# A change to a kernel

A Trainium2 kernel in raw Bass. Each change is traced through the code before it is run; then its result is given, and at the end why.

## The inputs

From the reference program:

~~~python
kernel_name = 'mk_conv_seq_d1_conv_nhwc768_a81cee'
_drawn_inputs = setup_inputs
def setup_inputs(seed: int = 0):
    np.random.seed(seed)
    _w = jnp.asarray
    def _rec_inputs():
        import jax
        import jax.numpy as jnp
        _gk = jax.random.key(seed)
        x = -4.65e-05 + 0.9999 * jax.random.normal(jax.random.fold_in(_gk, 1), (4, 128, 128, 768), jnp.float32)
        return x
    x = _rec_inputs()
    def _L0_conv_setup():
        import jax, jax.numpy as jnp
        import numpy as np
        B, H, W, C = (4, 128, 128, 768)
        NUM_BLOCKS = 8
        BLOCK = C // NUM_BLOCKS
        HSF = 1
        SCALE = 0.02
        LAMBD = 0.01
        HARD_FRAC = 1.0
        def softshrink(v, lambd):
            return jnp.where(v > lambd, v - lambd, jnp.where(v < -lambd, v + lambd, 0.0))
        key = jax.random.key(seed)
        ks = jax.random.split(key, 5)
        return {'x': jax.random.normal(ks[0], (B, H, W, C), dtype=jnp.float32), 'w1': SCALE * jax.random.normal(ks[1], (2, NUM_BLOCKS, BLOCK, BLOCK * HSF), dtype=jnp.float32), 'b1': SCALE * jax.random.normal(ks[2], (2, NUM_BLOCKS, BLOCK * HSF), dtype=jnp.float32), 'w2': SCALE * jax.random.normal(ks[3], (2, NUM_BLOCKS, BLOCK * HSF, BLOCK), dtype=jnp.float32), 'b2': SCALE * jax.random.normal(ks[4], (2, NUM_BLOCKS, BLOCK), dtype=jnp.float32)}
    _L0_conv_all = _L0_conv_setup()
    _L0_conv_in = {k: v for k, v in _L0_conv_all.items() if k in ('w1', 'b1', 'w2', 'b2', )}
    del _L0_conv_all
    return {
        "x": x,
        "L0_conv_w1": _L0_conv_in["w1"],
        "L0_conv_b1": _L0_conv_in["b1"],
        "L0_conv_w2": _L0_conv_in["w2"],
        "L0_conv_b2": _L0_conv_in["b2"],
    }
def setup_inputs(seed=0):
    import zlib
    import numpy as np
    out = dict(_drawn_inputs(seed))
    spreads = {}
    factors = {'L0_conv_b1': 8.0}
    for name, (base, spread) in spreads.items():
        noise = np.random.default_rng([zlib.crc32(name.encode()), seed]).standard_normal(out[name].shape)
        drawn = base * np.exp(spread * noise) if base else spread * noise
        out[name] = jnp.asarray(drawn.astype(out[name].dtype))
    for name, factor in factors.items():
        out[name] = (out[name] * factor).astype(out[name].dtype)
    return out
~~~

## The kernel

This version passes the check below.

~~~python
from contextlib import ExitStack
import concourse.bass as bass
from concourse import mybir
ACT = mybir.ActivationFunctionType
ALU = mybir.AluOpType
F32 = mybir.dt.float32
F32R = mybir.dt.float32r
B, H, W, C = 4, 128, 128, 768
NB = 8
CB = C // NB
LAMBD = 0.01
HC = H // 2 + 1
HS = H // 2 - 1
KW = W // 2 + 1
PAIRS = 2
STEPS = B * NB // PAIRS
CG = 4
NG = CB // CG
KU = 3
NU = 1 + (KW - 2) // KU
HG = 5
NF = HC // HG
STORE_AFTER = (3, 6, 9, 12)
LOADS = 4
STORES = 2 * len(STORE_AFTER)
WEIGHT_DMAS = 5
COLS = {}
_at = 0
for _name, _n in (("fwd_w", W), ("fwd_h", 2 * HC), ("inv_h", H), ("inv_w_even", W), ("inv_w_odd", W),
                  ("merge_even", H), ("merge_odd", H)):
    COLS[_name] = (_at, _at + _n)
    _at += _n
TABLE = _at
def transform_table():
    import numpy as np
    def cos(a, b):
        k = np.outer(a, b) % 128
        v = np.cos(2 * np.pi * k / 128)
        v[(k == 32) | (k == 96)] = 0.0
        return v
    def sin(a, b):
        return cos(a, b) * 0 + np.where(np.outer(a, b) % 64 == 0, 0.0, np.sin(2 * np.pi * (np.outer(a, b) % 128) / 128))
    n = np.arange(128)
    kw = np.arange(1, 64)
    kh = np.concatenate([np.arange(0, 65), -np.arange(1, 64)])
    fwd_w = np.zeros((128, 128))
    fwd_w[:, 0] = 1.0
    fwd_w[:, 1] = 1.0 - 2.0 * (n % 2)
    fwd_w[:, 2::2] = cos(n, kw)
    fwd_w[:, 3::2] = -sin(n, kw)
    half = np.arange(0, 65)
    fwd_h = np.concatenate([cos(n, half), sin(n, half)], 1)
    inv_h = np.concatenate([cos(kh, half), sin(kh, kw)], 1)
    inv_even = np.zeros((128, 128))
    inv_even[0] = 1.0
    inv_even[1] = 1.0 - 2.0 * (n % 2)
    inv_even[2::2] = 2.0 * cos(kw, n)
    inv_even[3::2] = -2.0 * sin(kw, n)
    inv_odd = np.zeros((128, 128))
    inv_odd[0] = -1.0
    inv_odd[1] = -(1.0 - 2.0 * (n % 2))
    inv_odd[2::2] = -2.0 * sin(kw, n)
    inv_odd[3::2] = -2.0 * cos(kw, n)
    flip = (kh[:, None] == -kh[None, :]) | ((kh[:, None] + kh[None, :]) == 128)
    eye = np.eye(128)
    merge_even = (eye + flip) / 2
    merge_odd = (eye - flip) / 2
    return np.concatenate([fwd_w / 128, fwd_h, inv_h, inv_even / 128, inv_odd / 128,
                           merge_even, merge_odd], 1).astype(np.float32)
def build(nc, x, w1, b1, w2, b2, table, out):
    with ExitStack() as ctx:
        def sb(name, shape, dt=F32):
            return ctx.enter_context(nc.sbuf_tensor(name, shape, dt))
        def sem(name):
            return ctx.enter_context(nc.semaphore(name))
        tab = sb("tab", [128, TABLE])
        xs = [sb(f"x{p}", [W, H, CB]) for p in range(PAIRS)]
        ydg = sb("ydg", [128, 128, CB])
        w1s = sb("w1s", [CB, 2, CB])
        w1n = sb("w1n", [CB, CB])
        b1s = sb("b1s", [CB, 2])
        w2r = sb("w2r", [CB + 1, 2, CB])
        w2i = sb("w2i", [CB, 2, CB])
        pcopy = [sb(f"pcopy{j}", [CB, KU, 2 * HC]) for j in range(2)]
        z = [sb(f"z{j}", [CB, 2, KU, H]) for j in range(2)]
        hid = [sb(f"hid{j}", [CB + 1, 2, KU, H]) for j in range(2)]
        clamped = [sb(f"clamped{j}", [128, KU, 2 * CB]) for j in range(2)]
        edge = sb("edge", [128, 2, 2, CB])
        vcopy = [sb(f"vcopy{j}", [W, HG, CB]) for j in range(3)]
        ps = ctx.enter_context(nc.psum_tensor("ps", [128, 8, 512], F32))
        table_loaded = sem("table_loaded")
        ones_set = sem("ones_set")
        x_loaded = [sem(f"x_loaded{p}") for p in range(PAIRS)]
        stored = [sem(f"stored{p}") for p in range(PAIRS)]
        weights_loaded = sem("weights_loaded")
        weights_ready = sem("weights_ready")
        line_done = sem("line_done")
        line_act = sem("line_act")
        line_dve = sem("line_dve")
        p_done = sem("p_done")
        q_done = sem("q_done")
        p_copied = sem("p_copied")
        z_ready = sem("z_ready")
        mix1r_done = sem("mix1r_done")
        mix1i_done = sem("mix1i_done")
        hid_ready = sem("hid_ready")
        mix2_done = sem("mix2_done")
        clamp_done = sem("clamp_done")
        shrunk = sem("shrunk")
        merge_done = sem("merge_done")
        merged = sem("merged")
        u_done = sem("u_done")
        v_done = sem("v_done")
        v_copied = sem("v_copied")
        plus_ready = sem("plus_ready")
        minus_ready = sem("minus_ready")
        y_ready = sem("y_ready")
        def mat(name):
            a, b = COLS[name]
            return tab[:, a:b]
        P_BANK, Q_BANK, O_BANK, M_BANK, E_BANK = 0, 1, 2, 4, 7
        def line_bank(stage, g):
            return (g + 2) % 8 if stage == 0 else g % 8
        def line_psum(bank):
            return ps[:, bank, :].rearrange("p (c k) -> p k c", c=CG)
        def odd_rows(g):
            return max(HG * g, 1), min(HG * g + HG, H // 2)
        def mirror(t, a, b):
            return t[:, H - a:H - b:-1, :]
        with nc.Block() as block:
            @block.sync
            def _(sp):
                sp.dma_start(tab[:], table).then_inc(table_loaded, 16)
                def load_x(n, b, p):
                    src = x[bass.ds(b, 1), :, :, bass.ds(n * CB, CB)].rearrange("o h w c -> (o w) h c")
                    for i in range(LOADS):
                        rows = slice(i * H // LOADS, (i + 1) * H // LOADS)
                        sp.dma_start(xs[p][:, rows, :], src[:, rows, :]).then_inc(x_loaded[p], 16)
                def load_weights(n):
                    one = bass.ds(n, 1)
                    sp.dma_start(w1s[:], w1[:, one].rearrange("r o i j -> (o i) r j")).then_inc(weights_loaded, 16)
                    sp.dma_start(b1s[:], b1[:, one].rearrange("r o (i z) -> (o i) r z", z=1)).then_inc(weights_loaded, 16)
                    sp.dma_start(w2r[0:CB], w2[:, one].rearrange("r o i j -> (o i) r j")).then_inc(weights_loaded, 16)
                    sp.dma_start(w2r[CB:CB + 1], b2[:, one].rearrange("r o j -> o r j")).then_inc(weights_loaded, 16)
                    sp.dma_start(w2i[:, 1, :], w2[0:1, one].rearrange("r o i j -> (r o i) j")).then_inc(weights_loaded, 16)
                with nc.allow_non_contiguous_dma(reason="biases, one element per partition"):
                    load_x(0, 0, 0)
                    load_weights(0)
                    load_x(0, 1, 1)
                    def step(t, last):
                        for p in range(PAIRS):
                            q = t * PAIRS + p
                            if p == PAIRS - 1 and not last:
                                sp.wait_ge(mix2_done, NU * q + NU)
                                load_weights((q + 1) // B)
                            b = q % B
                            dst = out[bass.ds(b, 1), :, :, bass.ds(q // B * CB, CB)].rearrange("o h w c -> (o w) h c")
                            a = 0
                            for g in STORE_AFTER:
                                e = HG * (g + 1)
                                sp.wait_ge(y_ready, NF * q + NF + g + 1)
                                sp.dma_start(dst[:, a:e, :], xs[p][:, a:e, :]).then_inc(stored[p], 16)
                                lo, hi = H - min(e, H // 2) + 1, H - max(a, 1) + 1
                                sp.dma_start(dst[:, lo:hi, :], xs[p][:, lo:hi, :]).then_inc(stored[p], 16)
                                a = e
                            sp.wait_ge(stored[p], (t + 1) * 16 * STORES)
                            if not last:
                                load_x((q + PAIRS) // B, (q + PAIRS) % B, p)
                    with sp.Fori(0, STEPS - 1) as t:
                        step(t, False)
                    step(STEPS - 1, True)
            @block.tensor
            def _(pe):
                def lines(q, t, p, stage):
                    src = xs[p] if stage == 0 else ydg
                    rhs = mat("fwd_w") if stage == 0 else mat("inv_h")
                    for g in range(NG):
                        bank = line_bank(stage, g)
                        if g >= 8:
                            freed = line_dve if g % 2 else line_act
                            pe.wait_ge(freed, NG * q + stage * NG // 2 + (g - 8) // 2 + 1)
                        elif stage == 0 and g % 2 == 0:
                            pe.wait_ge(y_ready, NF * q + NF - 4 + g // 2 + 1)
                        for j in range(CG):
                            mm = pe.matmul(ps[:, bank, j * 128:(j + 1) * 128], src[:, :, g * CG + j], rhs,
                                           start=True, stop=True)
                        mm.then_inc(line_done, 1)
                def lines_moved(q, stage):
                    n = NG * q + (stage + 1) * NG // 2
                    pe.wait_ge(line_act, n)
                    pe.wait_ge(line_dve, n)
                def fwd_h(q, v):
                    if v:
                        pe.wait_ge(z_ready, NU * q + v)
                    for part in range(2 if v else 1):
                        for k in range(KU if v else 2):
                            idx = 2 * (1 + KU * (v - 1) + k) + part if v else k
                            mm = pe.matmul(ps[0:CB, part, k * 2 * HC:(k + 1) * 2 * HC], ydg[:, idx, :], mat("fwd_h"),
                                           start=True, stop=True)
                        mm.then_inc((p_done, q_done)[part], 1)
                def mix1(q, v):
                    pe.wait_ge(z_ready, NU * q + v + 1)
                    if v:
                        pe.wait_ge(hid_ready, NU * q + v)
                    n = (KU if v else 2)
                    zr, zi = z[v % 2][:, 0, 0:n, :], z[v % 2][:, 1, 0:n, :]
                    o = [ps[0:CB, O_BANK + i, 0:n * H] for i in range(2)]
                    pe.matmul(o[0], w1s[:, 0, :], zr, start=True, stop=False)
                    pe.matmul(o[0], w1n[:], zi, start=False, stop=True).then_inc(mix1r_done, 1)
                    pe.matmul(o[1], w1s[:, 0, :], zi, start=True, stop=False)
                    pe.matmul(o[1], w1s[:, 1, :], zr, start=False, stop=True).then_inc(mix1i_done, 1)
                def mix2(q, v):
                    pe.wait_ge(hid_ready, NU * q + v + 1)
                    if v:
                        pe.wait_ge(shrunk, NU * q + v)
                    for k in range(KU if v else 2):
                        o = ps[:, M_BANK + k, 0:2 * CB]
                        pe.matmul(o, hid[v % 2][:, 0, k, :], w2r[:].rearrange("p r c -> p (r c)"),
                                  start=True, stop=False)
                        mm = pe.matmul(o, hid[v % 2][0:CB, 1, k, :], w2i[:].rearrange("p r c -> p (r c)"),
                                       start=False, stop=True)
                    mm.then_inc(mix2_done, 1)
                def merge(q):
                    pe.wait_ge(shrunk, NU * q + 1)
                    o = ps[:, E_BANK, 0:2 * CB].rearrange("p (k c) -> p k c", k=2)
                    pe.matmul(o, mat("merge_even"), edge[:, :, 0, :], start=True, stop=False)
                    pe.matmul(o, mat("merge_odd"), edge[:, :, 1, :], start=False, stop=True).then_inc(merge_done, 1)
                def rows(q, g):
                    bank = 2 * (g % 4)
                    if g >= 4:
                        pe.wait_ge(y_ready, NF * q + NF + g - 3)
                    a, b = odd_rows(g)
                    pe.matmul(ps[:, bank + 1, 0:(b - a) * CB], mat("inv_w_odd"),
                              ydg[:, HC + a - 1:HC + b - 1, :].rearrange("p h c -> p (h c)"),
                              start=True, stop=True).then_inc(v_done, 1)
                    pe.matmul(ps[:, bank, 0:HG * CB], mat("inv_w_even"),
                              ydg[:, HG * g:HG * g + HG, :].rearrange("p h c -> p (h c)"),
                              start=True, stop=True).then_inc(u_done, 1)
                pe.wait_ge(table_loaded, 16)
                pe.wait_ge(ones_set, 2)
                with pe.Fori(0, STEPS) as t:
                    for p in range(PAIRS):
                        q = t * PAIRS + p
                        pe.wait_ge(x_loaded[p], (t + 1) * 16 * LOADS)
                        lines(q, t, p, 0)
                        lines_moved(q, 0)
                        if p == 0:
                            pe.wait_ge(weights_ready, t + 1)
                        for v in range(NU + 2):
                            if v < NU:
                                fwd_h(q, v)
                            if 1 <= v <= NU:
                                mix1(q, v - 1)
                            if v >= 2:
                                mix2(q, v - 2)
                            if v == 4:
                                merge(q)
                        pe.wait_ge(shrunk, NU * q + NU)
                        pe.wait_ge(merged, q + 1)
                        lines(q, t, p, 1)
                        lines_moved(q, 1)
                        for g in range(NF):
                            rows(q, g)
            @block.scalar
            def _(act):
                def lines(q, stage):
                    for g in range(0, NG, 2):
                        act.wait_ge(line_done, 2 * NG * q + stage * NG + g + 1)
                        act.copy(ydg[:, :, g * CG:(g + 1) * CG], line_psum(line_bank(stage, g))).then_inc(line_act, 1)
                act.wait_ge(ones_set, 2)
                with act.Fori(0, STEPS) as t:
                    for p in range(PAIRS):
                        q = t * PAIRS + p
                        lines(q, 0)
                        if p == 0:
                            act.wait_ge(weights_loaded, (t + 1) * 16 * WEIGHT_DMAS)
                            act.mul(w1n[:], w1s[:, 1, :], -1.0)
                            act.mul(w2i[:, 0, :], w2r[0:CB, 1, :], -1.0).then_inc(weights_ready, 1)
                        for v in range(NU + 1):
                            if 1 <= v < NU:
                                act.wait_ge(p_done, NU * q + v + 1)
                                if v >= 2:
                                    act.wait_ge(z_ready, NU * q + v - 1)
                                act.copy(pcopy[v % 2][:].rearrange("p k n -> p (k n)"),
                                         ps[0:CB, P_BANK, 0:KU * 2 * HC]).then_inc(p_copied, 1)
                            if v >= 1:
                                u = v - 1
                                n = (KU if u else 2) * H
                                if u >= 2:
                                    act.wait_ge(mix2_done, NU * q + u - 1)
                                for i in range(2):
                                    act.wait_ge((mix1r_done, mix1i_done)[i], NU * q + u + 1)
                                    ins = act.activation(hid[u % 2][0:CB, i].rearrange("p k n -> p (k n)")[:, 0:n],
                                                         ps[0:CB, O_BANK + i, 0:n], ACT.Relu, bias=b1s[:, i:i + 1])
                                ins.then_inc(hid_ready, 1)
                            if v == 5:
                                act.wait_ge(merge_done, q + 1)
                                act.copy(ydg[:, 0:2, :].rearrange("p k c -> p (k c)"),
                                         ps[:, E_BANK, 0:2 * CB]).then_inc(merged, 1)
                        lines(q, 1)
                        for g in range(NF):
                            act.wait_ge(v_done, NF * q + g + 1)
                            if g >= 3:
                                act.wait_ge(y_ready, NF * q + NF + g - 2)
                            a, b = odd_rows(g)
                            act.copy(vcopy[g % 3][:, 0:b - a, :].rearrange("p h c -> p (h c)"),
                                     ps[:, 2 * (g % 4) + 1, 0:(b - a) * CB]).then_inc(v_copied, 1)
            @block.vector
            def _(dve):
                def lines(q, stage):
                    for g in range(1, NG, 2):
                        dve.wait_ge(line_done, 2 * NG * q + stage * NG + g + 1)
                        dve.tensor_copy(ydg[:, :, g * CG:(g + 1) * CG],
                                        line_psum(line_bank(stage, g))).then_inc(line_dve, 1)
                def modes(q, v):
                    zr, zi = z[v % 2][:, 0], z[v % 2][:, 1]
                    if v >= 2:
                        dve.wait_ge(mix1i_done, NU * q + v - 1)
                    if v == 0:
                        dve.wait_ge(p_done, NU * q + 1)
                        pp = ps[0:CB, P_BANK, 0:2 * 2 * HC].rearrange("p (k n) -> p k n", k=2)
                        dve.tensor_copy(zr[:, 0:2, 0:HC], pp[:, :, 0:HC])
                        dve.tensor_copy(zr[:, 0:2, HC:H], pp[:, :, 1:HC - 1])
                        dve.tensor_scalar(zi[:, 0:2, 0:HC], pp[:, :, HC:2 * HC], -1.0, None, ALU.mult)
                        dve.tensor_copy(zi[:, 0:2, HC:H], pp[:, :, HC + 1:2 * HC - 1]).then_inc(z_ready, 1)
                        return
                    pc = pcopy[v % 2]
                    pq = ps[0:CB, Q_BANK, 0:KU * 2 * HC].rearrange("p (k n) -> p k n", k=KU)
                    dve.wait_ge(p_copied, (NU - 1) * q + v)
                    dve.wait_ge(q_done, (NU - 1) * q + v)
                    dve.tensor_tensor(zr[:, :, 0:HC], pq[:, :, HC:2 * HC], pc[:, :, 0:HC], ALU.add)
                    dve.tensor_tensor(zr[:, :, HC:H], pc[:, :, 1:HC - 1], pq[:, :, HC + 1:2 * HC - 1], ALU.subtract)
                    dve.tensor_tensor(zi[:, :, 0:HC], pq[:, :, 0:HC], pc[:, :, HC:2 * HC], ALU.subtract)
                    dve.tensor_tensor(zi[:, :, HC:H], pq[:, :, 1:HC - 1], pc[:, :, HC + 1:2 * HC - 1],
                                      ALU.add).then_inc(z_ready, 1)
                def shrink(q, v):
                    n = KU if v else 2
                    d = ps[:, M_BANK:M_BANK + n, 0:2 * CB]
                    c = clamped[v % 2][:, 0:n, :]
                    if v:
                        lo = 2 * (1 + KU * (v - 1))
                        dst = ydg[:, lo:lo + 2 * KU, :].rearrange("p (k r) c -> p k (r c)", r=2)
                    else:
                        dst = edge[:].rearrange("p k r c -> p k (r c)")
                    dve.wait_ge(mix2_done, NU * q + v + 1)
                    if v >= 2:
                        dve.wait_ge(shrunk, NU * q + v - 1)
                    dve.tensor_scalar(c, d, LAMBD, -LAMBD, ALU.min, ALU.max).then_inc(clamp_done, 1)
                    dve.wait_ge(clamp_done, NU * q + v + 1)
                    dve.tensor_tensor(dst, d, c, ALU.subtract).then_inc(shrunk, 1)
                def finish(q, p, g):
                    a, b = odd_rows(g)
                    xm = mirror(xs[p], a, b)
                    u = ps[:, 2 * (g % 4), 0:HG * CB].rearrange("p (h c) -> p h c", c=CB)
                    dve.wait_ge(v_copied, NF * q + g + 1)
                    dve.tensor_tensor(xm, xm, vcopy[g % 3][:, 0:b - a, :], ALU.subtract).then_inc(minus_ready, 1)
                    xp = xs[p][:, HG * g:HG * g + HG, :]
                    dve.wait_ge(u_done, NF * q + g + 1)
                    dve.wait_ge(plus_ready, NF * q + g + 1)
                    dve.tensor_tensor(xp, u, xp, ALU.add)
                    dve.wait_ge(minus_ready, NF * q + g + 1)
                    dve.tensor_tensor(xm, u[:, a - HG * g:b - HG * g, :], xm, ALU.add).then_inc(y_ready, 1)
                dve.memset(hid[0][CB:CB + 1, 0], 1.0).then_inc(ones_set, 1)
                dve.memset(hid[1][CB:CB + 1, 0], 1.0).then_inc(ones_set, 1)
                dve.memset(clamped[0][0:1, 0, 0:1], 0.0).then_inc(y_ready, NF)
                dve.wait_ge(y_ready, NF)
                with dve.Fori(0, STEPS) as t:
                    for p in range(PAIRS):
                        q = t * PAIRS + p
                        lines(q, 0)
                        for v in range(NU + 2):
                            if v < NU:
                                modes(q, v)
                            if v >= 2:
                                shrink(q, v - 2)
                        lines(q, 1)
                        for g in range(NF):
                            finish(q, p, g)
            @block.gpsimd
            def _(pool):
                with pool.Fori(0, STEPS) as t:
                    for p in range(PAIRS):
                        q = t * PAIRS + p
                        for g in range(NF):
                            a, b = odd_rows(g)
                            xp = xs[p][:, a:b, :]
                            pool.wait_ge(v_copied, NF * q + g + 1)
                            pool.tensor_tensor(xp, xp, vcopy[g % 3][:, 0:b - a, :], ALU.add).then_inc(plus_ready, 1)
def kernel(x, L0_conv_w1, L0_conv_b1, L0_conv_w2, L0_conv_b2):
    import numpy as np
    import concourse.bacc as bacc
    from concourse.bass_utils import run_bass_kernel_spmd
    nc = bacc.Bacc("TRN2", target_bir_lowering=False, num_devices=1)
    arrays = {"x": x, "w1": L0_conv_w1, "b1": L0_conv_b1, "w2": L0_conv_w2, "b2": L0_conv_b2,
              "table": transform_table()}
    arrays = {name: np.ascontiguousarray(a) for name, a in arrays.items()}
    args = [nc.dram_tensor(f"in_{name}", a.shape, mybir.dt.from_np(a.dtype), kind="ExternalInput").ap()
            for name, a in arrays.items()]
    out = nc.dram_tensor("out", (B, H, W, C), F32, kind="ExternalOutput").ap()
    build(nc, *args, out)
    r = run_bass_kernel_spmd(nc, [{f"in_{name}": a for name, a in arrays.items()}], core_ids=[0])
    return r.results[0]["out"]
~~~

## The check

Each version is built for the chip and then run in the instruction-level simulator with its race detector on. The run must end, and the outputs must be finite and agree with the reference within bounds. A version can fail by a data race, a semaphore race, a deadlock, NaN or inf, wrong values, a read of memory that it has not written, or a refusal by the build. The simulator fills memory that was never written with NaN and refuses most reads of bytes that still belong to an earlier tile.

## Change 1, to the kernel above

~~~diff
--- before.py
+++ after.py
@@ -24,6 +24,7 @@
 LOADS = 4
 STORES = 2 * len(STORE_AFTER)
 WEIGHT_DMAS = 5
+LAG1, LAG2 = 2, 3
 COLS = {}
 _at = 0
 for _name, _n in (("fwd_w", W), ("fwd_h", 2 * HC), ("inv_h", H), ("inv_w_even", W), ("inv_w_odd", W),
@@ -77,12 +78,15 @@
         xs = [sb(f"x{p}", [W, H, CB]) for p in range(PAIRS)]
         ydg = sb("ydg", [128, 128, CB])
         w1s = sb("w1s", [CB, 2, CB])
-        w1n = sb("w1n", [CB, CB])
+        w1hi = sb("w1hi", [CB, 3, CB], F32R)
+        w1lo = sb("w1lo", [CB, 3, CB], F32R)
         b1s = sb("b1s", [CB, 2])
         w2r = sb("w2r", [CB + 1, 2, CB])
         w2i = sb("w2i", [CB, 2, CB])
         pcopy = [sb(f"pcopy{j}", [CB, KU, 2 * HC]) for j in range(2)]
         z = [sb(f"z{j}", [CB, 2, KU, H]) for j in range(2)]
+        zhi = [sb(f"zhi{j}", [CB, 2, KU, H], F32R) for j in range(2)]
+        zlo = [sb(f"zlo{j}", [CB, 2, KU, H], F32R) for j in range(2)]
         hid = [sb(f"hid{j}", [CB + 1, 2, KU, H]) for j in range(2)]
         clamped = [sb(f"clamped{j}", [128, KU, 2 * CB]) for j in range(2)]
         edge = sb("edge", [128, 2, 2, CB])
@@ -93,7 +97,8 @@
         x_loaded = [sem(f"x_loaded{p}") for p in range(PAIRS)]
         stored = [sem(f"stored{p}") for p in range(PAIRS)]
         weights_loaded = sem("weights_loaded")
-        weights_ready = sem("weights_ready")
+        w1hi_ready = sem("w1hi_ready")
+        w1lo_ready = sem("w1lo_ready")
         line_done = sem("line_done")
         line_act = sem("line_act")
         line_dve = sem("line_dve")
@@ -101,6 +106,8 @@
         q_done = sem("q_done")
         p_copied = sem("p_copied")
         z_ready = sem("z_ready")
+        zhi_ready = sem("zhi_ready")
+        zlo_ready = sem("zlo_ready")
         mix1r_done = sem("mix1r_done")
         mix1i_done = sem("mix1i_done")
         hid_ready = sem("hid_ready")
@@ -118,7 +125,18 @@
         def mat(name):
             a, b = COLS[name]
             return tab[:, a:b]
-        P_BANK, Q_BANK, O_BANK, M_BANK, E_BANK = 0, 1, 2, 4, 7
+        O_BANK, M_BANK, E_BANK = 4, 6, 0
+        M_STEP = 320
+        mixed = ps[:, M_BANK:M_BANK + 2, :].rearrange("p b n -> p (b n)")[:, 0:3 * M_STEP].rearrange(
+            "p (k n) -> p k n", k=KU)[:, :, 0:2 * CB]
+        def p_bank(v):
+            return 2 * (v % 2)
+        def q_bank(v):
+            return 2 * (v % 2) + 1
+        def count(v):
+            return KU if v else 2
+        def kws(v):
+            return 2 + KU * (v - 1) if v else 0
         def line_bank(stage, g):
             return (g + 2) % 8 if stage == 0 else g % 8
         def line_psum(bank):
@@ -151,7 +169,7 @@
                         for p in range(PAIRS):
                             q = t * PAIRS + p
                             if p == PAIRS - 1 and not last:
-                                sp.wait_ge(mix2_done, NU * q + NU)
+                                sp.wait_ge(mix2_done, KW * q + KW)
                                 load_weights((q + 1) // B)
                             b = q % B
                             dst = out[bass.ds(b, 1), :, :, bass.ds(q // B * CB, CB)].rearrange("o h w c -> (o w) h c")
@@ -190,36 +208,39 @@
                     pe.wait_ge(line_act, n)
                     pe.wait_ge(line_dve, n)
                 def fwd_h(q, v):
-                    if v:
-                        pe.wait_ge(z_ready, NU * q + v)
+                    if v >= 2:
+                        pe.wait_ge(z_ready, NU * q + v - 1)
                     for part in range(2 if v else 1):
-                        for k in range(KU if v else 2):
-                            idx = 2 * (1 + KU * (v - 1) + k) + part if v else k
-                            mm = pe.matmul(ps[0:CB, part, k * 2 * HC:(k + 1) * 2 * HC], ydg[:, idx, :], mat("fwd_h"),
+                        bank = (p_bank, q_bank)[part](v)
+                        for k in range(count(v)):
+                            idx = 2 * (kws(v) + k - 1) + part if v else k
+                            mm = pe.matmul(ps[0:CB, bank, k * 2 * HC:(k + 1) * 2 * HC], ydg[:, idx, :], mat("fwd_h"),
                                            start=True, stop=True)
                         mm.then_inc((p_done, q_done)[part], 1)
                 def mix1(q, v):
-                    pe.wait_ge(z_ready, NU * q + v + 1)
+                    pe.wait_ge(zlo_ready, NU * q + v + 1)
                     if v:
                         pe.wait_ge(hid_ready, NU * q + v)
-                    n = (KU if v else 2)
-                    zr, zi = z[v % 2][:, 0, 0:n, :], z[v % 2][:, 1, 0:n, :]
-                    o = [ps[0:CB, O_BANK + i, 0:n * H] for i in range(2)]
-                    pe.matmul(o[0], w1s[:, 0, :], zr, start=True, stop=False)
-                    pe.matmul(o[0], w1n[:], zi, start=False, stop=True).then_inc(mix1r_done, 1)
-                    pe.matmul(o[1], w1s[:, 0, :], zi, start=True, stop=False)
-                    pe.matmul(o[1], w1s[:, 1, :], zr, start=False, stop=True).then_inc(mix1i_done, 1)
+                    n = count(v)
+                    for i, (terms, done) in enumerate(((((0, 0), (2, 1)), mix1r_done), (((0, 1), (1, 0)), mix1i_done))):
+                        passes = []
+                        for wj, zj in terms:
+                            hi, lo = zhi[v % 2][:, zj, 0:n, :], zlo[v % 2][:, zj, 0:n, :]
+                            passes += [(w1lo[:, wj, :], hi), (w1hi[:, wj, :], lo), (w1hi[:, wj, :], hi)]
+                        for j, (w, m) in enumerate(passes):
+                            mm = pe.matmul(ps[0:CB, O_BANK + i, 0:n * H], w, m, start=(j == 0),
+                                           stop=(j == len(passes) - 1))
+                        mm.then_inc(done, 1)
                 def mix2(q, v):
                     pe.wait_ge(hid_ready, NU * q + v + 1)
                     if v:
                         pe.wait_ge(shrunk, NU * q + v)
-                    for k in range(KU if v else 2):
-                        o = ps[:, M_BANK + k, 0:2 * CB]
+                    for k in range(count(v)):
+                        o = mixed[:, k, :]
                         pe.matmul(o, hid[v % 2][:, 0, k, :], w2r[:].rearrange("p r c -> p (r c)"),
                                   start=True, stop=False)
-                        mm = pe.matmul(o, hid[v % 2][0:CB, 1, k, :], w2i[:].rearrange("p r c -> p (r c)"),
-                                       start=False, stop=True)
-                    mm.then_inc(mix2_done, 1)
+                        pe.matmul(o, hid[v % 2][0:CB, 1, k, :], w2i[:].rearrange("p r c -> p (r c)"),
+                                  start=False, stop=True).then_inc(mix2_done, 1)
                 def merge(q):
                     pe.wait_ge(shrunk, NU * q + 1)
                     o = ps[:, E_BANK, 0:2 * CB].rearrange("p (k c) -> p k c", k=2)
@@ -245,16 +266,16 @@
                         lines(q, t, p, 0)
                         lines_moved(q, 0)
                         if p == 0:
-                            pe.wait_ge(weights_ready, t + 1)
-                        for v in range(NU + 2):
+                            pe.wait_ge(w1hi_ready, t + 1)
+                            pe.wait_ge(w1lo_ready, t + 1)
+                        for v in range(NU + LAG2):
                             if v < NU:
                                 fwd_h(q, v)
-                            if 1 <= v <= NU:
-                                mix1(q, v - 1)
-                            if v >= 2:
-                                mix2(q, v - 2)
-                            if v == 4:
-                                merge(q)
+                            if LAG1 <= v < NU + LAG1:
+                                mix1(q, v - LAG1)
+                            if v >= LAG2:
+                                mix2(q, v - LAG2)
+                        merge(q)
                         pe.wait_ge(shrunk, NU * q + NU)
                         pe.wait_ge(merged, q + 1)
                         lines(q, t, p, 1)
@@ -274,29 +295,34 @@
                         lines(q, 0)
                         if p == 0:
                             act.wait_ge(weights_loaded, (t + 1) * 16 * WEIGHT_DMAS)
-                            act.mul(w1n[:], w1s[:, 1, :], -1.0)
-                            act.mul(w2i[:, 0, :], w2r[0:CB, 1, :], -1.0).then_inc(weights_ready, 1)
-                        for v in range(NU + 1):
+                            act.copy(w1hi[:, 0:2, :], w1s[:])
+                            act.mul(w1hi[:, 2, :], w1s[:, 1, :], -1.0)
+                            act.mul(w2i[:, 0, :], w2r[0:CB, 1, :], -1.0).then_inc(w1hi_ready, 1)
+                        for v in range(NU + LAG1):
                             if 1 <= v < NU:
                                 act.wait_ge(p_done, NU * q + v + 1)
                                 if v >= 2:
                                     act.wait_ge(z_ready, NU * q + v - 1)
                                 act.copy(pcopy[v % 2][:].rearrange("p k n -> p (k n)"),
-                                         ps[0:CB, P_BANK, 0:KU * 2 * HC]).then_inc(p_copied, 1)
-                            if v >= 1:
-                                u = v - 1
-                                n = (KU if u else 2) * H
+                                         ps[0:CB, p_bank(v), 0:KU * 2 * HC]).then_inc(p_copied, 1)
+                            if v < NU:
+                                act.wait_ge(z_ready, NU * q + v + 1)
+                                if v >= 2:
+                                    act.wait_ge(mix1i_done, NU * q + v - 1)
+                                act.copy(zhi[v % 2][:, :, 0:count(v), :], z[v % 2][:, :, 0:count(v), :]).then_inc(zhi_ready, 1)
+                            if v >= LAG1:
+                                u = v - LAG1
+                                n = count(u) * H
                                 if u >= 2:
-                                    act.wait_ge(mix2_done, NU * q + u - 1)
+                                    act.wait_ge(mix2_done, KW * q + kws(u - 1))
                                 for i in range(2):
                                     act.wait_ge((mix1r_done, mix1i_done)[i], NU * q + u + 1)
                                     ins = act.activation(hid[u % 2][0:CB, i].rearrange("p k n -> p (k n)")[:, 0:n],
                                                          ps[0:CB, O_BANK + i, 0:n], ACT.Relu, bias=b1s[:, i:i + 1])
                                 ins.then_inc(hid_ready, 1)
-                            if v == 5:
-                                act.wait_ge(merge_done, q + 1)
-                                act.copy(ydg[:, 0:2, :].rearrange("p k c -> p (k c)"),
-                                         ps[:, E_BANK, 0:2 * CB]).then_inc(merged, 1)
+                        act.wait_ge(merge_done, q + 1)
+                        act.copy(ydg[:, 0:2, :].rearrange("p k c -> p (k c)"),
+                                 ps[:, E_BANK, 0:2 * CB]).then_inc(merged, 1)
                         lines(q, 1)
                         for g in range(NF):
                             act.wait_ge(v_done, NF * q + g + 1)
@@ -315,17 +341,17 @@
                 def modes(q, v):
                     zr, zi = z[v % 2][:, 0], z[v % 2][:, 1]
                     if v >= 2:
-                        dve.wait_ge(mix1i_done, NU * q + v - 1)
+                        dve.wait_ge(zlo_ready, NU * q + v - 1)
                     if v == 0:
                         dve.wait_ge(p_done, NU * q + 1)
-                        pp = ps[0:CB, P_BANK, 0:2 * 2 * HC].rearrange("p (k n) -> p k n", k=2)
+                        pp = ps[0:CB, p_bank(0), 0:2 * 2 * HC].rearrange("p (k n) -> p k n", k=2)
                         dve.tensor_copy(zr[:, 0:2, 0:HC], pp[:, :, 0:HC])
                         dve.tensor_copy(zr[:, 0:2, HC:H], pp[:, :, 1:HC - 1])
                         dve.tensor_scalar(zi[:, 0:2, 0:HC], pp[:, :, HC:2 * HC], -1.0, None, ALU.mult)
                         dve.tensor_copy(zi[:, 0:2, HC:H], pp[:, :, HC + 1:2 * HC - 1]).then_inc(z_ready, 1)
                         return
                     pc = pcopy[v % 2]
-                    pq = ps[0:CB, Q_BANK, 0:KU * 2 * HC].rearrange("p (k n) -> p k n", k=KU)
+                    pq = ps[0:CB, q_bank(v), 0:KU * 2 * HC].rearrange("p (k n) -> p k n", k=KU)
                     dve.wait_ge(p_copied, (NU - 1) * q + v)
                     dve.wait_ge(q_done, (NU - 1) * q + v)
                     dve.tensor_tensor(zr[:, :, 0:HC], pq[:, :, HC:2 * HC], pc[:, :, 0:HC], ALU.add)
@@ -334,20 +360,21 @@
                     dve.tensor_tensor(zi[:, :, HC:H], pq[:, :, 1:HC - 1], pc[:, :, HC + 1:2 * HC - 1],
                                       ALU.add).then_inc(z_ready, 1)
                 def shrink(q, v):
-                    n = KU if v else 2
-                    d = ps[:, M_BANK:M_BANK + n, 0:2 * CB]
-                    c = clamped[v % 2][:, 0:n, :]
-                    if v:
-                        lo = 2 * (1 + KU * (v - 1))
-                        dst = ydg[:, lo:lo + 2 * KU, :].rearrange("p (k r) c -> p k (r c)", r=2)
-                    else:
-                        dst = edge[:].rearrange("p k r c -> p k (r c)")
-                    dve.wait_ge(mix2_done, NU * q + v + 1)
                     if v >= 2:
                         dve.wait_ge(shrunk, NU * q + v - 1)
-                    dve.tensor_scalar(c, d, LAMBD, -LAMBD, ALU.min, ALU.max).then_inc(clamp_done, 1)
-                    dve.wait_ge(clamp_done, NU * q + v + 1)
-                    dve.tensor_tensor(dst, d, c, ALU.subtract).then_inc(shrunk, 1)
+                    pieces = [(k, k + 1) for k in range(KU)] if v == NU - 1 else [(0, count(v))]
+                    for j, (a, b) in enumerate(pieces):
+                        d, c = mixed[:, a:b, :], clamped[v % 2][:, a:b, :]
+                        if v:
+                            lo = 2 * (kws(v) - 1)
+                            dst = ydg[:, lo + 2 * a:lo + 2 * b, :].rearrange("p (k r) c -> p k (r c)", r=2)
+                        else:
+                            dst = edge[:].rearrange("p k r c -> p k (r c)")
+                        dve.wait_ge(mix2_done, KW * q + kws(v) + b)
+                        dve.tensor_scalar(c, d, LAMBD, -LAMBD, ALU.min, ALU.max).then_inc(clamp_done, 1)
+                        dve.wait_ge(clamp_done, (NU - 1 + KU) * q + v + j + 1)
+                        ins = dve.tensor_tensor(dst, d, c, ALU.subtract)
+                    ins.then_inc(shrunk, 1)
                 def finish(q, p, g):
                     a, b = odd_rows(g)
                     xm = mirror(xs[p], a, b)
@@ -368,19 +395,29 @@
                     for p in range(PAIRS):
                         q = t * PAIRS + p
                         lines(q, 0)
-                        for v in range(NU + 2):
+                        for v in range(NU + LAG2):
                             if v < NU:
                                 modes(q, v)
-                            if v >= 2:
-                                shrink(q, v - 2)
+                            if v >= LAG2:
+                                shrink(q, v - LAG2)
                         lines(q, 1)
                         for g in range(NF):
                             finish(q, p, g)
             @block.gpsimd
             def _(pool):
                 with pool.Fori(0, STEPS) as t:
+                    pool.wait_ge(w1hi_ready, t + 1)
+                    pool.tensor_tensor(w1lo[:, 0:2, :], w1s[:], w1hi[:, 0:2, :], ALU.subtract)
+                    pool.tensor_tensor(w1lo[:, 2, :], w1hi[:, 1, :], w1s[:, 1, :], ALU.subtract).then_inc(w1lo_ready, 1)
                     for p in range(PAIRS):
                         q = t * PAIRS + p
+                        for v in range(NU):
+                            pool.wait_ge(zhi_ready, NU * q + v + 1)
+                            if v >= 2:
+                                pool.wait_ge(mix1i_done, NU * q + v - 1)
+                            n = count(v)
+                            pool.tensor_tensor(zlo[v % 2][:, :, 0:n, :], z[v % 2][:, :, 0:n, :],
+                                               zhi[v % 2][:, :, 0:n, :], ALU.subtract).then_inc(zlo_ready, 1)
                         for g in range(NF):
                             a, b = odd_rows(g)
                             xp = xs[p][:, a:b, :]
~~~

### Trace

1. The diff, hunk by hunk.
- LAG1, LAG2 = 2, 3.
- `w1n` goes; F32R tensors `w1hi`, `w1lo`, `zhi`, `zlo` come in.
- `weights_ready` becomes `w1hi_ready` and `w1lo_ready`; `zhi_ready` and `zlo_ready` are new.
- Banks: P/Q alternate over 0..3, O is 4 and 5, `mixed` covers 6 and 7 at step 320, E is 0.
- SP: the weight reload waits for `mix2_done` at KW*q+KW.
- PE: `fwd_h` waits one step less, `mix1` does six F32R passes per output, `mix2` increments per k, `merge` moves after the loop.
- ACT: fills `w1hi` and `zhi`; the merge copy moves after the loop.
- DVE: `modes` waits on `zlo_ready`; `shrink` is split into three pieces at v = NU-1.
- Pool: computes `w1lo` and `zlo`.

2. Constants. KW = 65, KU = 3, NU = 1 + 63//3 = 22. `mix2_done` per q: 2 + 21*3 = 65 = KW, which agrees with the SP wait. kws(1) = 2, kws(2) = 5, kws(21) = 62, and 62+3 = 65. `clamp_done` per q: 21 + 3 = 24 = NU-1+KU. The index 2*(kws(v)+k-1)+part equals the old 2*(1+KU*(v-1)+k)+part.

3. SBUF bytes per partition. tab: 898 columns, 3592. xs 98304, ydg 49152, w1s 768, b1s 8, w2r 768, w2i 768, pcopy 3120, z 6144, hid 6144, clamped 4608, edge 1536, vcopy 5760. New: w1hi and w1lo 2304, zhi and zlo 12288. The total is 195264, about 191 KiB against about 208 KiB, so it fits.

4. Layout of `mixed`. The k slices, each 192 wide, start at flat columns 0, 320 and 640.
- k=0: columns 0..191, bank 6.
- k=1: columns 320..511, bank 6, ending exactly at the bank edge.
- k=2: columns 640..831, bank 7 columns 128..319.
No matmul output crosses a bank. The groups k=0 and k=1 share bank 6, but k=0 closes with stop=True before k=1 starts. The second start clears bits only, and the k=0 data stays readable.

5. `shrink` for v < 21. One piece, waiting `mix2_done >= KW*q + kws(v) + count(v)`. For v=0 that is 2, for v=1 it is 5; all matmuls of that v are complete. `mix2(v+1)` waits `shrunk >= NU*q+v+1` before it overwrites the banks. This is ordered both ways.

6. `shrink` for v = 21, q = 0. Pieces are (0,1), (1,2), (2,3). Piece 0 waits `mix2_done >= 62+1 = 63`, which the second matmul of k=0 gives. DVE then runs `dve.tensor_scalar(c, d, ...)` and the subtract, both reading `mixed[:, 0:1, :]`, bank 6 columns 0..191, all 128 partitions. Is PE still writing bank 6? The k loop of `mix2` has no wait inside it, so the two matmuls of k=1 follow at once into bank 6 columns 320..511 on the same partitions. Their increment is value 64, and piece 0 does not wait for it. PE waits for nothing from DVE between k=0 and k=1 either. So a PE write and a DVE read of one bank and quadrant are unordered. The Trainium skill, "PSUM — Partial Sum Buffer", states that this collides even at disjoint columns and that PSUM is to be guarded by bank, not by address. In the passing version each k had a bank of its own and DVE waited for all of them. This is a PSUM bank conflict, at the end of the first spectral loop. Piece 1 (wait 64) reads bank 6 while k=2 writes bank 7, which is safe.

7. What comes earlier: F32R operands. ACT writes F32R SBUF through `act.copy` and `act.mul`, 4-byte elements. Pool reads an F32 and an F32R input and writes F32R, all in SBUF. The matmul has F32R on both operands, 96 partitions, 96 output partitions and N = 256 or 384, within 512. Whether the builder accepts F32R as a Pool operand, the Trainium skill does not say, and the printed lines show no violation. Numerically hi + lo = value whatever the rounding, and only lo*lo is dropped. `w1lo[:, 2]` = hi1 - w1s1 = -(lo1), matching `w1hi[:, 2]` = -w1. The terms are real = w0*zr + (-w1)*zi and imaginary = w0*zi + w1*zr, as before.

8. Weights. Pool waits `w1hi_ready >= t+1`, carried by the last of three ACT instructions in FIFO order, so `w1hi` is written. Weights reload every step t but the last after `mix2_done` reaches 65*(2t+2); Pool's read of `w1s` precedes `w1lo_ready`, which PE waits for before any mix. The overwrite of `w1hi` and `w1lo` at t+1 follows `weights_loaded`, itself behind the last mix2 of step t. The reload is issued at p=1, while q=2t+1 has finished with the weights, as in the old order.

9. z, zhi, zlo. `modes(v)` overwrites z[v%2] after `zlo_ready >= NU*q+v-1`, Pool's subtract for v-2, which itself followed ACT's copy for v-2. ACT and Pool overwrite zhi and zlo after `mix1i_done >= NU*q+v-1`, that is mix1(v-2) complete. Pool's read of z is covered through `zhi_ready`, since ACT waited on `z_ready`. At v=0 only two rows are written and two read.

10. P and Q banks. `fwd_h(v)` reuses the banks of v-2 after `z_ready >= NU*q+v-1`, which is modes(v-2), itself behind `p_copied`. For v=0 and 1, `lines_moved` frees all banks. ACT reads p_bank and DVE reads q_bank, different banks. At v=0 only DVE reads bank 0.

11. Deadlock? PE order in trip v: fwd(v), mix1(v-2), mix2(v-3). ACT in trip v: pcopy(v), zhi(v), relu(v-2). mix1(v-2) needs zlo(v-2) and hid(v-3), from ACT's trips v-2 and v-1. relu(v-3) needs mix2(v-5), from PE's trip v-2. mix2(v-3) needs shrink(v-4), from DVE's trip v-1, behind modes(v-1), which needs fwd(v-1). ACT's zhi(v) needs mix1(v-2) from PE's trip v, which needs only earlier ACT trips. The wait `KW*q + kws(u-1)` at u=2 is 2, mix2(0) complete; at u=3 it is 5. Every wait points backward, so no cycle forms.

12. ydg and merge. shrink(v) overwrites rows read by fwd(v), which completed before mix2(v) in PE order. `merge` writes bank 0, last used by fwd(20). ACT's read of it precedes `z_ready` for v=20, and PE knows this through `zlo_ready` in mix1(20). ACT's copy to `ydg[:, 0:2]` follows `merge_done`, and PE waits `merged` before stage 1. Meanwhile DVE reads banks 6 and 7 only.

13. Weighing. Counts, space, values and wait order all close. The one fault shown by the printed lines is step 6: DVE reads bank 6 on `mix2_done` 63 while the k=1 matmuls write the same bank with no order between them, once per q, first at q=0. A detector that tracks bytes alone would see disjoint columns and let it pass. A refusal of the F32R operands would come earlier but has no support in the printed lines. The forecast is a data race in the form of a PSUM bank conflict.

Verdict before the run: it fails with a data race (chance of passing: 27 in 100).

### Result

The version failed with a data race.

~~~text
PsumBankConflict: PSUM bank conflict (core 0): DVE READ(ps) and the earlier PE WRITE(ps) both use PSUM bank 6, partitions 0-31, and nothing orders them: the earlier instruction is PE instruction #616 and engine DVE is only synchronized with PE instructions through #614.
Prior Instruction I-1150 :  PE Matmult out=[dt.float32@ps_set+3392:[[4096, 128], [1, 192]]] in=[dt.float32@w2i_set:[[192, 96], [1, 192]], dt.float32@hid1_set+512:[[768, 96], [1, 128]]] start_tensor_calc=False stop_tensor_calc=True tile_size=(128, 128) tile_position=(0, 0)  update:S[mix2_done]++1
Current Instruction I-3895 : DVE TensorScalarPtr wait:S[mix2_done]>=R[DVE_tmp_3892] out=[dt.float32@clamped1_set:[[576, 128], [1, 192]]] in=[dt.float32@ps_set+3072:[[4096, 128], [1, 192]], 0.01, -0.01] op0=AluOpType.min reverse0=False op1=AluOpType.max reverse1=False apply_transpose=False is_tensor_scalar_addr=False is_scalar_tensor_tensor=False is_tensor_tensor_scan=False negate_second_output=False  update:S[clamp_done]++1
~~~

## Trying a fix

Step 6 found it: Matmult I-1150 writes `ps_set+3392` (k=1, bank 6) as PE #616, while TensorScalarPtr I-3895 reads `ps_set+3072` (k=0), synchronized only through #614. The slices sharing bank 6 must form one piece, with the `clamp_done` total adjusted.

~~~diff
--- before.py
+++ after.py
@@ -363,5 +363,5 @@
                     if v >= 2:
                         dve.wait_ge(shrunk, NU * q + v - 1)
-                    pieces = [(k, k + 1) for k in range(KU)] if v == NU - 1 else [(0, count(v))]
+                    pieces = [(0, 2), (2, KU)] if v == NU - 1 else [(0, count(v))]
                     for j, (a, b) in enumerate(pieces):
                         d, c = mixed[:, a:b, :], clamped[v % 2][:, a:b, :]
@@ -373,5 +373,5 @@
                         dve.wait_ge(mix2_done, KW * q + kws(v) + b)
                         dve.tensor_scalar(c, d, LAMBD, -LAMBD, ALU.min, ALU.max).then_inc(clamp_done, 1)
-                        dve.wait_ge(clamp_done, (NU - 1 + KU) * q + v + j + 1)
+                        dve.wait_ge(clamp_done, (NU + 1) * q + v + j + 1)
                         ins = dve.tensor_tensor(dst, d, c, ALU.subtract)
                     ins.then_inc(shrunk, 1)
~~~

The first piece now waits for `mix2_done` 64 at q=0, so both groups of bank 6 are complete; k=2 writes only bank 7, which the second piece reads after 65. The new risk is the count: 21 single pieces plus two give 23 clamps per q, which `NU + 1` matches. A fault hidden later, in merge, the second line stage or the next loop trip, remains possible, but the recounted waits there close. Chance of passing: 84 in 100.

The patched version passed the check.

The run confirms that the joined piece and the new `clamp_done` total pass together; the patched version was not run on a chip. The patch cures the fault and gives up the overlap of the k=0 shrink with the k=1 matmuls; the overlap with k=2 stays. "must form one piece" is too strong: separate pieces that both wait for 64 at q=0 would also order the accesses. Neither hunk was tested alone.

## Why change 1 failed

The rule comes from the message and from the Trainium skill, "PSUM — Partial Sum Buffer": two engines that use one bank and quadrant at the same time collide even at disjoint columns, so something must order their accesses. By that page a chip raises a collision error, with possibly wrong reads, when the accesses overlap.

The trace in hindsight. Step 6 decided it, with the right cause. Step 7 left open whether the builder accepts the F32R operands; the version built and ran, and the patched version keeps those lines, so the builder accepts them. Its "whatever the rounding" is too strong: `lo` is itself written to an F32R tensor, and a rounding there that dropped bits of `lo` would leave hi + lo different from the value; the pass shows only that the outputs stay within the bounds. Step 13 doubted whether the detector tracks banks or bytes; the message shows that it tracks bank and partition range. The patched version also bears out the waits of steps 8 to 12 in the simulator, which settles nothing about the chip.

To carry over. When several matmul outputs are packed into one PSUM bank and a reader is split to start after a partial semaphore count, map each slice to its bank and check that every matmul that writes the bank being read, in the same quadrants, is ordered before or after the read, not only the matmuls that write the columns being read.
